# A change to a kernel

A Trainium2 kernel in raw Bass. Each change is traced through the code before it is run; then its result is given, and at the end why.

## The inputs

From the reference program:

~~~python
kernel_name = 'mk_recurrent_d1_jaxref_r4_06ed44'
~~~

The reference program's inputs, by name, type and shape:

~~~text
L0_attn_x: float32 [2, 4096, 256]
L0_attn_wq: float32 [256, 256]
L0_attn_bq: float32 [256]
L0_attn_wk: float32 [256, 256]
L0_attn_bk: float32 [256]
L0_attn_wv: float32 [256, 256]
L0_attn_bv: float32 [256]
L0_attn_wo: float32 [256, 256]
L0_attn_bo: float32 [256]
L0_attn_dw_w: float32 [256, 1, 3]
L0_attn_dw_b: float32 [256]
L0_attn_pw_w: float32 [192, 256]
L0_attn_pw_b: float32 [192]
L0_attn_rel_scale: float32 []
L0_ffn_Wr: float32 [8, 256]
L0_ffn_br: float32 [8]
L0_ffn_Wl1: float32 [8, 256, 1024]
L0_ffn_bl1: float32 [8, 1024]
L0_ffn_Wl2: float32 [8, 512, 256]
L0_ffn_bl2: float32 [8, 256]
L0_ffn_biases_N: float32 [8]
~~~

## The kernel

This version passes the check below. Parts that the changes do not touch are left out, as marked.

~~~python
import math
from contextlib import ExitStack
import concourse.bass as bass
import numpy as np
from concourse import mybir
P = 128
F32 = mybir.dt.float32
BF16 = mybir.dt.bfloat16
I32 = mybir.dt.int32
U32 = mybir.dt.uint32
ACT = mybir.ActivationFunctionType
ALU = mybir.AluOpType
AX = mybir.AxisListType
ds = bass.ds
BATCH, SEQ, D = 2, 4096, 256
TOKENS = BATCH * SEQ
TILES = TOKENS // P
KC = D // P
HEADS, SAMPLES = 16, 12
DH = D // HEADS
HR = HEADS * SAMPLES
# ... lines 22 to 24 left out
EXPERTS, HID, TOPK = 8, 512, 2
NB = 3
HC = HID // P
# ... lines 28 to 34 stand in the diff
HIGH = SLOTS // LOW
LISTED = TOPK * TILES
# ... lines 37 to 39 left out
BAND_SLOTS = 4
MOE_SLOTS = 8
W1_SLOTS = 3
ROW_SLOTS = 10
# ... lines 44 to 46 left out
GSLOTS = 4
# ... lines 48 to 53 left out
HSLOTS = 4
LAG = 2
BLOCKS = 4
RB = SAMPLES // BLOCKS
# ... lines 58 to 63 left out
HALF_PAIRS = PAIRS // 2
SUB = 32
# ... lines 66 to 73 left out
SKEYS = SUB + 2 * REACH - 1
# ... lines 75 to 97 left out
FREE_SLOT, FREE_SLOTS = 5, 5
PARTS_AT = MID_F // KC - FREE_SLOT * PAIRS
# ... lines 100 to 118 stand in the diff
    return ap[:, None, :].broadcast_to([P, RB, BQ])
def sample_at(x):
    return RB * (x % BLOCKS) + x // BLOCKS
class StepBuffers:
    def __init__(self, mid, slope):
        def at(first, *shape):
# ... lines 125 to 132 left out
        self.base = at(BASE_AT, BLOCKS, TH)
# ... lines 134 to 136 left out
        self.xsT = at(XST_AT, KC, PAIR)
# ... lines 138 to 144 left out
    def low_end(self, act, rel_low):
        return act.activation(self.base.rearrange("p b (g h) -> p g b h", h=HPAIRS), self.slope[:, :, 0:BLOCKS], ACT.Identity,
                              bias=rel_low[:, 0:1])
    def high_ends(self, act, rel_low):
        act.activation(self.last4.rearrange("p b (g h) -> p g b h", h=HPAIRS), self.slope[:, :, KNOTS - BLOCKS:], ACT.Identity,
                       bias=rel_low[:, 0:1])
# ... lines 151 to 161 left out
    def product(self, V, i, slot):
        rows = self.bend.rearrange("p j t -> p (j t)")
# ... lines 164 to 169 left out
    def __init__(self, eng, sem, base=0):
        self.eng, self.sem, self.base, self.n = eng, sem, base, 0
# ... lines 172 to 179 left out
def front_block(nc, io, dram, keep):
    with ExitStack() as ctx:
        def sb(name, shape, dt=F32):
            return ctx.enter_context(nc.sbuf_tensor(name, shape, dt))
# ... lines 184 to 200 left out
        prod, biased = per_token(slope_mem, 0), per_token(slope_mem, 1)
# ... lines 202 to 217 left out
        count = prod
        upto = biased
        rank = is_top
        zero_te = sb("zero_te", [P, TILES])
        total = sb("total", [P, EXPERTS])
        below = sb("below", [P, P])
# ... lines 224 to 234 stand in the diff
        slot_i = sb("slot_i", [P, TOPK, TILES], U32)
        high_part = sb("high_part", [P, TOPK, TILES], U32)
        slot_low = sb("slot_low", [P, TOPK * TILES])
        slot_high = sb("slot_high", [P, TOPK * TILES])
        list_row = high_part[:].rearrange("p k t -> p (k t)")
# ... lines 240 to 245 left out
        base = sb("base", [P, SEQ // P])
# ... lines 247 to 260 left out
        pCount = ps("pCount", [P, 2 * EXPERTS])
# ... lines 262 to 269 left out
        consts = sem("consts")
# ... lines 271 to 319 left out
        TAIL = VROWS - TOKENS - REACH
# ... lines 321 to 327 stand in the diff
            return REACH + n * GTOK + n // GROUPS_PER_SEQ
        def base_of(n, a):
            c = n % GROUPS_PER_SEQ * GROUP + a
            return base[:, c:c + 1]
        def x_in(n):
            return x_slots[n % ROWS_AHEAD].rearrange("p (a c) -> p a c", a=GROUP)
        def rows_of(n):
# ... lines 335 to 340 stand in the diff
        def _(sp):
            def load_x(n):
                sp.dma_start(x_in(n), io["x"][rows_of(n), :].rearrange("(a p) c -> p a c", p=P)).then_inc(
# ... lines 344 to 354 left out
                sp.dma_start(bass.AP(dram["S"].tensor, (n * GROUP + a) * S_TILE, [[S_ROW, P], [4 * S_BLOCK, HALVES], [1, S_ROW]]),
                             Sx[:, a]).then_inc(sx_stored[a], 16)
# ... lines 357 to 432 left out
        def _(pool):
# ... lines 434 to 436 left out
            nc.gpsimd.affine_select(out=keep["ident"][:], in_=keep["ident"][:], compare_op=ALU.not_equal, fill=1.0,
                                    base=0, pattern=[[-1, P]], channel_multiplier=1).then_inc(zeros_set, 1)
            for row, rows in ((0, REACH), (REACH + TOKENS, TAIL)):
                pool.dma_start(dram["v"][row:row + rows, :], zeros[0:rows, :]).then_inc(pads_set, 16)
            nc.gpsimd.memset(ones[:], 1.0).then_inc(consts, 1)
            pool.wait_ge(consts, 1)
            nc.gpsimd.affine_select(out=below[:], in_=ones[:], compare_op=ALU.is_gt, fill=0.0, base=0,
# ... lines 444 to 450 stand in the diff
            nc.gpsimd.iota(token_i[:].rearrange("p (k t) -> p k t", k=TOPK), pattern=[[0, TOPK], [P, TILES]], base=-TOKENS,
                           channel_multiplier=1).then_inc(consts, 1)
            pool.wait_ge(consts, CONSTS)
            pool.dma_start(dram["list"].rearrange("(p n) o -> p (n o)", p=P), spare_i[:]).then_inc(list_set, 16)
            pool.dma_start(dram["moe"][TOKENS:, :].rearrange("(s p) c -> p s c", p=P), zeros[:, None, :].broadcast_to([P, 2, D])).then_inc(pads_set, 16)
            pool.dma_start(dram["xn"][TOKENS:, 0:D].rearrange("(s p) c -> p s c", p=P), zeros[:, None, :].broadcast_to([P, 2, D])).then_inc(pads_set, 16)
            pool.dma_start(dram["xn"][TOKENS:, D:].rearrange("(s p) c -> p s c", p=P),
                           zeros[:, None, 0:EXPERTS].broadcast_to([P, 2, EXPERTS])).then_inc(pads_set, 16)
            pool.wait_ge(gates_ready, 1)
            for q in range(4):
                some = slice(q * TILES // 4, (q + 1) * TILES // 4)
                pool.dma_start(dram["xn"][0:TOKENS].rearrange("(t p) c -> p t c", p=P)[:, some, D:], scores[:, some]).then_inc(gates_stored, 16)
# ... lines 463 to 469 left out
            def first_w1():
# ... lines 471 to 478 stand in the diff
                if q == 2:
                    first_w1()
            scatter(range(LISTED - 8, LISTED))
            pool.wait_ge(scattered, 16 * LISTED)
# ... lines 483 to 495 left out
        def _(act):
# ... lines 497 to 519 left out
            def evacuate_k(m):
                for c in range(KC):
                    act.wait_ge(qk_done, 2 * KC * m + c + 1)
                    nc.scalar.activation(kT[:, c, kcol(m):kcol(m) + GTOK], pQK[:, c], ACT.Identity,
                                         bias=bqk_col[:, KC + c:KC + c + 1]).then_inc(qk_ready, 1)
            def evacuate_q(m):
                act.wait_ge(qk_done, 2 * KC * (m + 1))
                for c in range(KC):
                    nc.scalar.activation(qT[:, c, qcol(m):qcol(m) + GTOK], pQK[:, c], ACT.Identity,
                                         bias=bqk_col[:, c:c + 1]).then_inc(qk_ready, 1)
# ... lines 530 to 731 left out
        def _(dve):
# ... lines 733 to 735 left out
            def per_tile(ap):
                return ap[:, None, :].broadcast_to(TE)
# ... lines 738 to 830 left out
            def gate_values():
# ... lines 832 to 836 left out
                V.tensor_tensor(scores[:], scores[:], per_expert(top[:]), ALU.mult).then_inc(gates_ready, 1)
            def count_rows():
                for e in range(EXPERTS):
                    ins = V.tensor_tensor_scan(upto[:, :, e], count[:, :, e], zero_te[:], 0.0, ALU.add, ALU.add)
                chain(ins)
                V.tensor_copy(total[:], upto[:, TILES - 1, :]).then_inc(totals_ready, 1)
# ... lines 843 to 872 stand in the diff
            def open_products(some):
# ... lines 874 to 952 left out
            V.tensor_copy(tile_row[:], keep["tile_exp"][:])
# ... lines 954 to 995 left out
            V.tensor_scalar(keep["inv"][:], list_f[:], float(TOKENS), None, ALU.add).then_inc(tokens_known, 1)
# ... lines 997 to 1000 left out
def mix_block(nc, io, dram, keep):
    with ExitStack() as ctx:
        def sb(name, shape, dt=F32):
            return ctx.enter_context(nc.sbuf_tensor(name, shape, dt))
# ... lines 1005 to 1009 left out
        assert W2_F == MOE_SLOTS * UNIT_F and W1_F == 2 * LATE_F and W1_AT + LATE_F + ROW_SLOTS * UNIT_F <= SHARED_F
        shared, w2, w1, xs = keep["shared"], keep["w2"], keep["w1"], keep["xs"]
# ... lines 1012 to 1018 stand in the diff
        step_at = keep["step"]
        slope, bend, posT, score = step_at.slope, step_at.bend, step_at.posT, step_at.score
        base, last4, tail4, offset = step_at.base, step_at.last4, step_at.tail4, step_at.offset
# ... lines 1022 to 1028 stand in the diff
        b1, rel_low, rel_fall, shift = keep["b1"], keep["rel_low"], keep["rel_fall"], keep["shift"]
        b2 = sb("b2", [NB, EXPERTS, D], BF16)
        bo = sb("bo", [NB, D], BF16)
# ... lines 1032 to 1035 left out
        sums = parts.rearrange("p j (a r b s h) -> p j a r b s h", a=GROUP, r=RB, b=WBLOCKS, h=HEADS)[:, :, :, 0, :, 0]
        wgt = sb("wgt", [P, GROUP, KEYS, HEADS])
# ... lines 1038 to 1044 stand in the diff
        pY = ps("pY", [P, 2, D])
        pBT = ps("pBT", [P, SUBS, P])
        pO = ps("pO", [P, 2, D])
        pT = [[pBT, pX[:].rearrange("p k (i n) -> p (k i) n", n=P)],
              [pA[:, 2 * c:2 * c + 2].rearrange("p k (i n) -> p (k i) n", n=P) for c in range(KC)]]
        pV = [pB[:, 2 * u] for u in range(2)]
        pJ = [pY[:, 0], pO[:, 0]]
        w1_loaded, w2_loaded, xs_loaded = keep["w1_loaded"], keep["w2_loaded"], keep["xs_loaded"]
        wo_loaded = sem("wo_loaded")
        consts = sem("mix_consts")
        go = sem("go3")
# ... lines 1056 to 1058 left out
        a_done = sem("a_done")
        b_done = sem("b_done")
        a_ready = sem("a_ready")
        b_ready = sem("b_ready")
        hid_ready = sem("hid_ready")
        y_done = sem("y_done")
        ys_ready = sem("ys_ready")
        ys_stored = [sem(f"ys_stored{u}") for u in range(2)]
# ... lines 1067 to 1077 left out
        v_loaded = [sem(f"v_loaded{f}") for f in range(BAND_SLOTS)]
# ... lines 1079 to 1084 left out
        gate_taken = sem("gate_taken")
# ... lines 1086 to 1091 left out
        moe_ready = sem("moe_ready")
        out_ready = sem("out_ready")
# ... lines 1094 to 1103 stand in the diff
                eng.wait_ge(stored, count)
        def keys_of(n, e):
# ... lines 1106 to 1108 left out
        LAST = STEPS - 1
# ... lines 1110 to 1118 left out
        def _(sp):
# ... lines 1120 to 1137 left out
            def tile_in(n):
                f = n % BAND_SLOTS
                if n < BAND_SLOTS:
                    sp.wait_ge(zeroed, 2 if f < 2 else 3)
                else:
                    sp.wait_ge(pv_done, n - BAND_SLOTS + 1)
                if n < BAND_SLOTS:
                    for e in range(2):
                        sp.dma_start(slot_v(f)[e:ROWS:2, :, e * HALF:(e + 1) * HALF], keys_of(n, e)).then_inc(v_loaded[f], 16)
                if n // GROUP < BY_SP:
                    sp.wait_ge(w_stored, 16 * (n // GROUP + 1))
                else:
                    sp.wait_ge(end_w_stored, 16 * (n // GROUP - BY_SP + 1))
                for s in range(SUBS):
                    sp.dma_start(band[s:P:SUBS, f], band_of(n, s)).then_inc(band_loaded[f], 16)
            front_over(sp)
            sp.dma_start(b2[:], dram["bias"][:, :, 0:D]).then_inc(b_loaded, 16)
            sp.dma_start(wo[:], io["w_oT"].rearrange("(k p) n -> p k n", p=P)).then_inc(wo_loaded, 16)
            sp.dma_start(bo[:], dram["bias"][:, 0, D:]).then_inc(wo_loaded, 16)
            sp.dma_start(bv[:], io["b_v"].rearrange("(k p) -> p k", p=P), allow_slow_non_contiguous=True).then_inc(wo_loaded, 16)
# ... lines 1158 to 1164 left out
            with sp.Fori(STEPS - BY_SP + 1, BY_SP - 1) as it:
                store_weights(it)
# ... lines 1167 to 1206 stand in the diff
                    pool.sem_inc(go, 1)
                    load_xs(n + 2, u)
                if n >= LAG + 1:
                    take_y(n - LAG - 1, 1 - u)
            for n in range(LAG):
                pair_io(n, n % 2, first=n == 0, left=SLOT_PAIRS - n)
            front_over(pool)
            load_w1(LAG + 1)
            nc.gpsimd.memset(wgt[:], 0.0).then_inc(zeroed, 1)
# ... lines 1216 to 1222 stand in the diff
            def load_moe(k):
                if k >= MOE_SLOTS:
                    pool.wait_ge(out_ready, k - MOE_SLOTS + 1)
                    pool.sem_inc(go, 1)
                pool.dma_start(moe[:, k % MOE_SLOTS], unit_rows(dram["moe"], k)).then_inc(moe_loaded[k % MOE_SLOTS], 16)
            def store_unit(k):
                pool.wait_ge(out_ready, k + 1)
                pool.sem_inc(go, 1)
                pool.dma_start(unit_rows(io["out"], k), proj[:, k % ROW_SLOTS], accum_op=ALU.add).then_inc(out_stored[k % ROW_SLOTS], 16)
            def store_tile(t):
                pool.wait_ge(out_ready, LAST + t % GROUP + 1)
                pool.sem_inc(go, 1)
                pool.dma_start(io["out"][t * P:(t + 1) * P, :], proj[:, LAST % ROW_SLOTS, t % GROUP], accum_op=ALU.add).then_inc(
                    out_stored[LAST % ROW_SLOTS], 16)
            def store_weights(group):
                pool.wait_ge(w_ready, group + 1)
                pool.sem_inc(go, 1)
# ... lines 1240 to 1243 left out
            def reload_slope(it):
# ... lines 1245 to 1247 left out
                pool.sem_inc(go, 1)
                for to, rows in keep["slopes_in"](it):
                    pool.dma_start(to, rows).then_inc(end_s_loaded, 16)
                pool.dma_start(posn.rearrange("p (a c) -> p a c", a=GROUP), pos_in(it)).then_inc(end_posn_loaded, 16)
# ... lines 1252 to 1258 stand in the diff
            pool.wait_ge(filled, 16 * STEPS)
            unit = 0
            for it in range(BY_SP, STEPS):
                for place in range(len(PLACES) - 1):
                    for k in range(UNITS_AT[it - BY_SP + 1].get(place, 0)):
# ... lines 1264 to 1282 left out
        def _(act):
            def evacuate_x(n):
# ... lines 1285 to 1312 stand in the diff
                last = n == SLOT_PAIRS - 1
# ... lines 1314 to 1320 stand in the diff
            def evacuate_band(t, c):
# ... lines 1322 to 1324 left out
                nc.scalar.activation(bandT[0:ROWS, t % 2, c * SUBS:(c + 1) * SUBS], pT[t % 2][c][0:ROWS], ACT.Identity).then_inc(bt_ready, 1)
# ... lines 1326 to 1332 left out
            def load_v(n):
                f = n % BAND_SLOTS
                act.wait_ge(pv_done, n - BAND_SLOTS + 1)
                for e in range(2):
                    act.dma_start(slot_v(f)[e:ROWS:2, :, e * HALF:(e + 1) * HALF], keys_of(n, e)).then_inc(v_loaded[f], 16)
            def evacuate_proj(t):
                k = t // GROUP
# ... lines 1340 to 1346 stand in the diff
            def prepare(it):
# ... lines 1348 to 1352 left out
                step_at.turn(nc.scalar, posn, shift).then_inc(posT_ready, 1)
# ... lines 1354 to 1361 left out
            def exponent(it):
                act.wait_ge(shift_ready, it + 1)
                if not (isinstance(it, int) and it == 0):
# ... lines 1365 to 1367 left out
            def gate_unit(k):
                act.wait_ge(moe_loaded[k % MOE_SLOTS], 16 * (k // MOE_SLOTS + 1))
# ... lines 1370 to 1376 stand in the diff
                    take_expert(n + 1, 1 - u)
                if n >= LAG:
                    evacuate_y(n - LAG, u, n // 2 - 1)
# ... lines 1380 to 1395 left out
            for t in range(TILES + 1):
# ... lines 1397 to 1407 left out
                if t in END_GATE_AT:
                    gate_unit(END_GATE_AT.index(t))
                if t in END_PREPARE_AT:
                    prepare(STEPS - len(END_PREPARE_AT) + END_PREPARE_AT.index(t))
        @block.tensor
        def _(pe):
            eye = keep["ident"]
# ... lines 1415 to 1437 stand in the diff
                pe.wait_ge(band_loaded[j], 16 * SUBS * i + 16 * SUBS)
                for c in range(KC):
                    if not (isinstance(t, int) and t < 2):
# ... lines 1441 to 1445 left out
            def times_v(t, j, i):
# ... lines 1447 to 1451 left out
                for c in range(KC):
                    for s in range(SUBS):
                        for w in range(SUBS):
                            q = c * SUBS + w
                            col = c * P + s * SUB
                            mm = nc.tensor.matmul(pV[u][2 * DH * w:2 * DH * (w + 1), col:col + SUB],
                                                  slot_v(j)[0:ROWS, s].rearrange("p (j q) -> p q j", q=HPAIRS)[:, q],
                                                  bandT[0:ROWS, u, q, s:P:SUBS], start=True, stop=True)
                mm.then_inc(pv_done, 1)
            def project(t, u):
                pe.wait_ge(outT_ready, t + 1)
                if not (isinstance(t, int) and t < 2):
                    pe.wait_ge(pj_ready, t - 1)
# ... lines 1465 to 1494 stand in the diff
                period(n)
            pe.wait_ge(consts, 1)
            pe.wait_ge(w2_loaded, 16 * HC)
            pe.wait_ge(b_loaded, 16)
            for n in range(LAG, SLOT_PAIRS):
                period(n)
            pe.wait_ge(a_ready, SLOT_PAIRS)
            pe.wait_ge(b_ready, SLOT_PAIRS)
            pe.wait_ge(xsT_ready, SLOT_PAIRS)
# ... lines 1504 to 1510 stand in the diff
                    t = i * GROUP + j
                    if not (first and j == 0 or last and j == GROUP - 1):
                        transpose_band(t + 1, (j + 1) % GROUP, i + (j + 1) // GROUP)
                    times_v(t, j, i)
                    if first and j == 1:
                        pe.wait_ge(ys_ready, SLOT_PAIRS)
# ... lines 1517 to 1522 left out
            project(TILES - 1, 1)
        @block.vector
        def _(dve):
            V = nc.vector
            V.memset(ones3[:], 1.0).then_inc(consts, 1)
# ... lines 1528 to 1534 stand in the diff
                dve.wait_ge(leaned, it + 1)
                step_at.bends(V).then_inc(s_used, 1)
            def products(it, some):
                if 0 in some:
                    dve.wait_ge(s_used, it + 1)
                    dve.wait_ge(posT_ready, it + 1)
                for i in some:
                    ins = step_at.product(V, i, i)
                return ins
# ... lines 1544 to 1569 left out
            def normalise(chain):
                both = prob.rearrange("p (g s h) -> p g s h", s=WSUB, h=HEADS)
                half = parts[:, 0, 0:HALF_PAIRS]
                rows = half.rearrange("p (a r q) -> p a r q", a=GROUP, r=RB)
# ... lines 1574 to 1685 left out
def build(nc, io):
    dram = {
        "xn": nc.dram_tensor("xn_rows", [TOKENS + SPARE, XROW], F32).ap(),
        "S": nc.dram_tensor("S_rows", [TILES, S_TILE], F32).ap(),
        "v": nc.dram_tensor("v_rows", [VROWS, D], F32).ap(),
        "pos": nc.dram_tensor("pos_rows", [TOKENS, HR], F32).ap(),
        "moe": nc.dram_tensor("moe_rows", [TOKENS + SPARE, D], F32).ap(),
        "list": nc.dram_tensor("slot_list", [SLOTS, 1], I32).ap(),
        "bias": nc.dram_tensor("bias_parts", [NB, EXPERTS, 2 * D], BF16).ap(),
        "band": nc.dram_tensor("band_rows", [TOKENS, BAND], F32).ap(),
    }
    with ExitStack() as ctx:
        def sb(name, shape, dt=F32):
            return ctx.enter_context(nc.sbuf_tensor(name, shape, dt))
# ... lines 1700 to 1706 stand in the diff
            "rel": sb("rel", [P, 1]),
            "rel_low": sb("rel_low", [P, 1]),
            "rel_fall": sb("rel_fall", [P, 1]),
            "shift": sb("shift", [P, BLOCKS]),
# ... lines 1711 to 1716 left out
                     bass.AP(dram["S"].tensor, it * GROUP * S_TILE + (q * 2 + f) * S_BLOCK,
                             [[S_PITCH, SUB], [S_TILE, GROUP], [1, KNOTS * HPAIRS]])) for q in range(SUBS) for f in range(2)]
# ... lines 1719 to 1726 left out
        keep["w2_loaded"] = ctx.enter_context(nc.semaphore("w2_loaded"))
# ... lines 1728 to 1741 left out
def kernel(**inputs):
# ... lines 1743 to 1769 left out
    io = {k: nc.dram_tensor(f"in_{k}", v.shape, F32, kind="ExternalInput").ap() for k, v in arrays.items()}
    io["out"] = nc.dram_tensor("out", (TOKENS, D), F32, kind="ExternalOutput").ap()
# ... lines 1772 to 1774 left out
~~~

## The check

Each version is built for the chip and then run in the instruction-level simulator with its race detector on. The run must end, and the outputs must be finite and agree with the reference within bounds. A version can fail by a data race, a semaphore race, a deadlock, NaN or inf, wrong values, a read of memory that it has not written, or a refusal by the build. The simulator fills memory that was never written with NaN and refuses most reads of bytes that still belong to an earlier tile. The race detector takes semaphore waits and drains, with what follows from them, as order. Queue order serves between TensorE's matmuls and transposes, except in the row-tile case below; on another engine it does not order a compute instruction's write after an earlier compute instruction's read, whatever the distance. It also counts as data races, when nothing orders them, two engines on one PSUM bank and 32-partition quadrant, reads included; two matmuls from different row tiles of one tiling mode into one bank and quadrant; and two Pool instructions in which different Q7 cores both read or both write the same 16 partitions, the cores being counted from each operand's start partition. A wait on an engine's compute instruction covers its earlier compute instructions. Most reads of SBUF or PSUM bytes last written under another tensor's name are refused, padding included.

## Change 1, to the kernel above

~~~diff
--- before.py
+++ after.py
@@ -28,7 +28,11 @@
 GROUP = 4
 GTOK = GROUP * P
 GROUPS_PER_SEQ = SEQ // GTOK
-SLOT_PAIRS = TOKENS * TOPK // (2 * P) + EXPERTS - 1
+HALF_SLOTS = TOKENS * TOPK // P + EXPERTS - 1
+WHOLE_PAIRS = (TOKENS * TOPK // P - EXPERTS) // 2
+SPLIT_PAIRS = (HALF_SLOTS - 2 * WHOLE_PAIRS + 1) // 2
+SLOT_PAIRS = WHOLE_PAIRS + SPLIT_PAIRS
+RUN, SPLIT_AT = 8, 4
 PAIR = 2 * P
 SLOTS = SLOT_PAIRS * PAIR
 LOW = P
@@ -100,19 +104,31 @@
 OPENING_FROM = 9
 EARLY_W2 = SEQ // (EXPERTS * D)
 PLACES = ("half products", "products", "half scores", "scores", "weights 0", "weights 1", "weights 2", "weights 3", "end")
-GATES_AT = ((0, 2, 3, 4, 6, 7), (0, 2, 3, 5, 6, 8), (1, 2, 4, 5, 7), (0, 1, 3, 4, 6, 7), (0, 2, 3, 5, 6, 8), (0, 2, 4, 5, 6),
-            (0, 1, 2, 4, 6, 7), (0, 1, 3, 4, 6, 7), (0, 2, 3, 5, 6, 8), (1, 2, 4, 5, 7), (0, 1, 3, 4, 6, 7), (0, 2, 3, 4, 6, 8), (0, 2))
-EXPONENT_AFTER = (0, 6, 12, 17, 23, 29, 35, 40, 46, 52, 57, 63, 69)
-PREPARE_AFTER = (3, 8, 14, 20, 26, 31, 37, 43, 48, 54, 60, 66)
-END_EXPONENT_AT = (6, 24, 42)
-END_PREPARE_AT = (1, 14)
-END_GATE_AT = (5, 9, 13, 17, 22, 25, 29, 33, 37, 41, 45, 49, 53, 56, 58, 60)
-UNITS_AT = ({}, {}, {2: 1, 4: 1, 6: 1}, {0: 1, 2: 1, 4: 1, 6: 1}, {4: 1, 6: 1, 7: 1})
+W1_USES = [(n, s) for n in range(SLOT_PAIRS) for s in range(2 if n % (RUN + 1) == SPLIT_AT and n < SLOT_PAIRS - 1 else 1)]
+FIRST_USE = [sum(m < n for m, s in W1_USES) for n in range(SLOT_PAIRS + 1)]
+GATES_AT = ((1, 2, 3, 5, 6), (0, 1, 2, 4, 6, 7), (0, 1, 3, 4, 6, 7), (0, 2, 3, 5, 6), (0, 1, 2, 4, 6, 7), (0, 1, 3, 4, 6, 7),
+            (0, 2, 3, 5, 6, 8), (1, 2, 4, 5, 7), (0, 1, 3, 4, 6, 7), (0, 2, 3, 5, 6, 8), (0, 2, 4, 5, 7), (0, 1, 3, 4, 6, 7))
+EXPONENT_AFTER = (0, 6, 12, 17, 23, 28, 34, 40, 45, 51, 57, 62)
+PREPARE_AFTER = (2, 8, 14, 19, 25, 31, 36, 42, 48, 53, 59, 65)
+END_EXPONENT_AT = (2, 18, 35, 50)
+END_PREPARE_AT = (9, 26)
+END_GATE_AT = (8, 11, 14, 17, 21, 25, 29, 33, 37, 41, 45, 49, 53, 56, 58, 60)
+UNITS_AT = ({}, {6: 1, 8: 1}, {0: 1, 2: 1, 4: 1, 6: 1}, {0: 1, 2: 1, 5: 1}, {})
 def anchors():
     step = np.arange(SAMPLES, dtype=np.float32) * np.float32(1.0 / (SAMPLES - 1))
     a = np.float32(-RHO) * (np.float32(1) - step) + np.float32(RHO) * step
     a[-1] = RHO
     return [float(v) for v in a]
+def is_split(n):
+    return n % (RUN + 1) == SPLIT_AT
+def halves(n):
+    return 1 if n == SLOT_PAIRS - 1 else 2
+def uses_of(n):
+    return range(FIRST_USE[n], FIRST_USE[n + 1])
+def w1_slot(use):
+    return use if use < 2 else (0, 2, 1)[(use - 2) % W1_SLOTS]
+def w1_loads(use):
+    return sum(w1_slot(m) == w1_slot(use) for m in range(use + 1))
 def in_rows(ap):
     return ap.rearrange("p (r q) -> p r q", r=RB)
 def each_row(ap):
@@ -224,11 +240,15 @@
         ones = sb("ones", [P, P])
         rows_i = sb("rows_i", [P, EXPERTS], I32)
         rows = sb("rows", [P, EXPERTS])
+        odd_i = sb("odd_i", [P, EXPERTS], I32)
         ends = sb("ends", [P, EXPERTS])
         start = sb("start", [P, EXPERTS])
         slot = sb("slot", [P, TOPK, TILES])
-        tile_row = sb("tile_row", [1, SLOT_PAIRS])
-        tile_exp = sb("tile_exp", [1, SLOT_PAIRS])
+        tile_row = sb("tile_row", [1, HIGH])
+        tile_exp = sb("tile_exp", [1, HIGH])
+        odd = sb("odd", [P, EXPERTS])
+        odds = sb("odds", [P, EXPERTS])
+        jump = sb("jump", [P, EXPERTS])
         list_f = sb("list_f", [P, HIGH])
         spare_i = sb("spare_i", [P, HIGH], I32)
         token_i = sb("token_i", [P, TOPK * TILES], I32)
@@ -321,7 +341,7 @@
         HALVES = SUBS // 2
         WEIGHTS = 16 * 7
         ROUTE_WEIGHTS = WEIGHTS + 16 * 5
-        CONSTS = 8
+        CONSTS = 11
         def qcol(n):
             return n * GTOK + 2 * (n // GROUPS_PER_SEQ) + 1
         def kcol(n):
@@ -335,6 +355,8 @@
             return slice(n * GTOK, (n + 1) * GTOK)
         block = keep["block"]
         step = keep["step"]
+        assert SLOT_PAIRS == (RUN + 1) * (SPLIT_PAIRS - 1) + SPLIT_AT + 1 and HALF_SLOTS == 2 * SLOT_PAIRS - 1
+        assert RUN == 8 and WHOLE_PAIRS == RUN * (SPLIT_PAIRS - 1) + SPLIT_AT and 2 * SPLIT_AT + 2 * WHOLE_PAIRS == 2 * RUN * SPLIT_PAIRS
         assert XST_AT <= SEQ + 2 and FREE_SLOTS * PAIRS <= SEQ + 2 and PARTS_AT >= XST_AT + KC * PAIR + 3 * TH
         assert PARTS_AT + (PARTS + 1) * PAIRS + 2 * KC * P <= MID_F
         @block.sync
@@ -444,7 +466,13 @@
                                     pattern=[[1, P]], channel_multiplier=-1).then_inc(consts, 1)
             nc.gpsimd.iota(rows_i[:], pattern=[[-1, EXPERTS]], base=EXPERTS, channel_multiplier=0).then_inc(consts, 1)
             nc.gpsimd.iota(base_i[:], pattern=[[P, SEQ // P]], base=0, channel_multiplier=1).then_inc(consts, 1)
-            nc.gpsimd.iota(keep["tile_exp"][:], pattern=[[PAIR, SLOT_PAIRS]], base=0, channel_multiplier=0).then_inc(consts, 1)
+            first, step_h = 2 * SPLIT_AT, 2 * (RUN + 1)
+            nc.gpsimd.iota(keep["tile_exp"][:, 0:first], pattern=[[P, first]], base=0, channel_multiplier=0).then_inc(consts, 1)
+            nc.gpsimd.iota(keep["tile_exp"][:, first + 2:].rearrange("o (m r) -> o m r", r=step_h)[:, :, 0:2 * RUN],
+                           pattern=[[2 * RUN * P, SPLIT_PAIRS - 1], [P, 2 * RUN]], base=first * P, channel_multiplier=0).then_inc(consts, 1)
+            nc.gpsimd.iota(keep["tile_exp"][:, first:HIGH - 2].rearrange("o (m r) -> o m r", r=step_h)[:, :, 0:2],
+                           pattern=[[PAIR, SPLIT_PAIRS - 1], [P, 2]], base=WHOLE_PAIRS * PAIR, channel_multiplier=0).then_inc(consts, 1)
+            nc.gpsimd.iota(keep["tile_exp"][:, HIGH - 2:], pattern=[[P, 2]], base=(SLOT_PAIRS - 1) * PAIR, channel_multiplier=0).then_inc(consts, 1)
             nc.gpsimd.iota(head_i[:], pattern=[[0, 1]], base=0, channel_multiplier=1).then_inc(consts, 1)
             nc.gpsimd.iota(spare_i[:].rearrange("p (n s) -> p n s", s=2), pattern=[[0, HIGH // 2], [P, 2]], base=0,
                            channel_multiplier=1).then_inc(consts, 1)
@@ -471,8 +499,8 @@
                 pool.wait_ge(experts_known, 1)
                 pool.wait_ge(s_done, EARLY_FROM * GROUP)
                 for n in range(2):
-                    e = pool.value_load(keep["tile_exp"][0:1, n:n + 1], min_val=0, max_val=EXPERTS - 1)
-                    pool.dma_start(keep["w1"][:, n], io["w_l1"][ds(e, 1), :, :].rearrange("o (k p) n -> p (o k) n", p=P)).then_inc(
+                    e = pool.value_load(keep["tile_exp"][0:1, 2 * n:2 * n + 1], min_val=0, max_val=EXPERTS - 1)
+                    pool.dma_start(keep["w1"][:, 1 - n], io["w_l1"][ds(e, 1), :, :].rearrange("o (k p) n -> p (o k) n", p=P)).then_inc(
                         keep["w1_loaded"][n], 16)
             for q in range(4):
                 scatter(range(q * LISTED // 4, min((q + 1) * LISTED // 4, LISTED - 8)))
@@ -843,30 +871,52 @@
                 chain(V.tensor_tensor(rank, upto, count, ALU.subtract))
             def find_slots():
                 dve.wait_ge(prefix_ready, 1)
-                chain(V.tensor_scalar(rows_i[:], pCount[:, EXPERTS:2 * EXPERTS], float(PAIR - 1), None, ALU.add))
-                shift = PAIR.bit_length() - 1
-                chain(V.tensor_scalar(rows_i[:], rows_i[:], shift, shift, ALU.logical_shift_right, ALU.logical_shift_left))
+                half = P.bit_length() - 1
+                chain(V.tensor_scalar(rows_i[:], pCount[:, EXPERTS:2 * EXPERTS], float(P - 1), None, ALU.add))
+                chain(V.tensor_scalar(odd_i[:], rows_i[:], half, 1, ALU.logical_shift_right, ALU.bitwise_and))
+                chain(V.tensor_scalar(rows_i[:], rows_i[:], half + 1, half + 1, ALU.logical_shift_right, ALU.logical_shift_left))
+                V.tensor_copy(odd[:], odd_i[:])
                 chain(V.tensor_copy(rows[:], rows_i[:]))
+                V.tensor_tensor_scan(odds[:], odd[:], zero_te[:, 0:EXPERTS], 0.0, ALU.add, ALU.add)
                 chain(V.tensor_tensor_scan(ends[:], rows[:], zero_te[:, 0:EXPERTS], 0.0, ALU.add, ALU.add))
-                chain(V.tensor_tensor(start[:], ends[:], rows[:], ALU.subtract))
-                chain(V.tensor_tensor(start[:], start[:], pCount[:, 0:EXPERTS], ALU.add))
+                V.tensor_tensor(start[:], ends[:], rows[:], ALU.subtract)
+                chain(V.tensor_tensor(jump[:], odds[:], odd[:], ALU.subtract))
+                V.tensor_tensor(start[:], start[:], pCount[:, 0:EXPERTS], ALU.add)
+                chain(V.scalar_tensor_tensor(jump[:], jump[:], float(P), ends[:], ALU.mult, ALU.subtract))
+                chain(V.tensor_scalar(jump[:], jump[:], ends[:, EXPERTS - 1:EXPERTS], None, ALU.add))
                 chain(V.tensor_tensor(rank, rank, per_tile(start[:]), ALU.add))
+                chain(V.tensor_tensor(prod, rank, per_tile(ends[:]), ALU.is_ge))
+                chain(V.tensor_tensor(prod, prod, per_tile(jump[:]), ALU.mult))
+                chain(V.tensor_tensor(rank, rank, prod, ALU.add))
                 for k in range(TOPK):
                     chain(V.tensor_tensor(prod, rank, chosen[k], ALU.mult))
                     chain(V.tensor_reduce(slot[:, k], prod, AX.X, ALU.add))
-                chain(V.tensor_copy(slot_i[:], slot[:]))
-                shift = LOW.bit_length() - 1
-                chain(V.tensor_scalar(high_part[:], slot_i[:], shift, None, ALU.logical_shift_right))
-                chain(V.tensor_copy(slot_high[:], high_part[:].rearrange("p k t -> p (k t)")))
+                part = high_part[:].rearrange("p k t -> p (k t)")
+                run, place = list_f[:, 0:LISTED], slot[:].rearrange("p k t -> p (k t)")
+                lead = 2 * (RUN - SPLIT_AT)
+                chain(V.tensor_scalar(slot_i[:], slot[:], float(lead * P), None, ALU.add))
+                chain(V.tensor_scalar(high_part[:], slot_i[:], half + 4, None, ALU.logical_shift_right))
+                chain(V.tensor_copy(run, part))
+                chain(V.tensor_scalar(high_part[:], slot_i[:], half + 1, RUN - 1, ALU.logical_shift_right, ALU.bitwise_and))
+                chain(V.tensor_copy(place, part))
+                chain(V.tensor_scalar(high_part[:], slot_i[:], half, None, ALU.logical_shift_right))
+                chain(V.tensor_copy(slot_high[:], part))
                 chain(V.tensor_scalar(slot_i[:], slot_i[:], LOW - 1, None, ALU.bitwise_and))
-                chain(V.tensor_copy(slot_low[:], slot_i[:].rearrange("p k t -> p (k t)")))
+                V.tensor_copy(slot_low[:], slot_i[:].rearrange("p k t -> p (k t)"))
+                chain(V.tensor_scalar(place, place, float(2 * RUN), float(-2 * RUN * SPLIT_PAIRS), ALU.mult, ALU.add))
+                chain(V.scalar_tensor_tensor(place, run, float(SPLIT_PAIRS), place, ALU.is_ge, ALU.mult))
+                chain(V.scalar_tensor_tensor(place, run, 2.0, place, ALU.mult, ALU.add))
+                chain(V.scalar_tensor_tensor(slot_high[:], slot_high[:], float(-lead), place, ALU.add, ALU.add))
                 V.scalar_tensor_tensor(list_row, slot_low[:], float(HIGH), slot_high[:],
                                        ALU.mult, ALU.add).then_inc(list_rows, 1)
             def experts_of_pairs():
-                chain(V.tensor_scalar(tile_exp[:], tile_row[:], ends[0:1, 0:1], None, ALU.is_ge))
-                for e in range(1, EXPERTS - 1):
-                    chain(V.scalar_tensor_tensor(tile_exp[:], tile_row[:], ends[0:1, e:e + 1], tile_exp[:],
-                                                 ALU.is_ge, ALU.add))
+                whole = ends[0:1, EXPERTS - 1:EXPERTS]
+                V.tensor_scalar(odds[:], odds[:], float(P), ends[:, EXPERTS - 1:EXPERTS], ALU.mult, ALU.add)
+                chain(V.tensor_scalar(tile_exp[:], tile_row[:], whole, -float(EXPERTS - 1), ALU.is_ge, ALU.mult))
+                for e in range(EXPERTS - 1):
+                    for up_to in (ends, odds):
+                        chain(V.scalar_tensor_tensor(tile_exp[:], tile_row[:], up_to[0:1, e:e + 1], tile_exp[:],
+                                                     ALU.is_ge, ALU.add))
                 V.tensor_copy(keep["tile_exp"][:], tile_exp[:]).then_inc(experts_known, 1)
             opening = Chain(dve, first_chain)
             at, up = FREE_SLOT, FREE_SLOT + 2
@@ -1012,7 +1062,7 @@
         hid = shared[:, HID_AT:HID_AT + HID_F].rearrange("p (h c n) -> p h c n", h=HSLOTS, c=HC)
         act_a = shared[:, ACT_AT:ACT_AT + ACT_F].rearrange("p (u c n) -> p u c n", u=2, c=HC)
         ys = shared[:, YS_AT:YS_AT + YS_F].rearrange("p (u s c) -> p u s c", u=2, s=2)
-        ys_last = act_a[:, 1, 0:2]
+        ys_last = act_a[:, SLOT_PAIRS % 2, 0:2]
         moe = shared[:, 0:W2_F].rearrange("p (k a c) -> p k a c", k=MOE_SLOTS, a=GROUP)
         late_v = shared[:, W1_AT:W1_AT + LATE_F].rearrange("p (u s c) -> p u s c", u=2, s=SUBS)
         proj = shared[:, W1_AT + LATE_F:W1_AT + LATE_F + ROW_SLOTS * UNIT_F].rearrange("p (k a c) -> p k a c", k=ROW_SLOTS, a=GROUP)
@@ -1022,7 +1072,7 @@
         xsT, smax, mass, parts, prob, outT = step_at.xsT, step_at.smax, step_at.mass, step_at.parts, step_at.prob, step_at.outT
         gslope = sb("gslope", [P, KNOTS + 2, TH])
         ones3 = sb("ones3", [NB, P], BF16)
-        b1sel = sb("b1sel", [P, 2, 2 * HC])
+        b1sel = sb("b1sel", [P, 2, 2, 2 * HC])
         gsel = sb("gsel", [P, GSLOTS, 2])
         wo = sb("wo", [P, KC, D])
         bv = sb("bv", [P, KC])
@@ -1038,7 +1088,7 @@
         band = sb("band", [P, BAND_SLOTS, BAND])
         bandT = sb("bandT", [P, 2, HPAIRS, P])
         v = sb("vk", [P, 2, SUBS, D])
-        w1_slots = [w1[:, 0], w1[:, 1], bandT[:].rearrange("p u q n -> p (u q n)").rearrange("p (k n) -> p k n", k=KC)]
+        w1_slots = [w1[:, 1], w1[:, 0], bandT[:].rearrange("p u q n -> p (u q n)").rearrange("p (k n) -> p k n", k=KC)]
         pX = ps("pX", [P, KC, PAIR])
         pA = ps("pA", [P, HC, PAIR])
         pB = ps("pB", [P, HC, PAIR])
@@ -1094,10 +1144,8 @@
         out_stored = [sem(f"out_stored{u}") for u in range(ROW_SLOTS)]
         chain_sem = sem("attn_chain")
         block = keep["block"]
-        def w1_slot(n):
-            return n if n < 2 else (0, 2, 1)[(n - 2) % W1_SLOTS]
-        def w1_loads(n):
-            return sum(w1_slot(m) == w1_slot(n) for m in range(n + 1))
+        def ys_total(u):
+            return 16 * sum(halves(n) for n in range(SLOT_PAIRS) if n % 2 == u)
         def front_over(eng):
             eng.wait_ge(keep["front_pos_ready"], STEPS)
             for stored, count in keep["front_stored"]:
@@ -1167,40 +1215,49 @@
                 load_pos(it + 1)
                 reload_slope(it + 3)
                 fill_out(it)
+            for n in range(BAND_SLOTS):
+                tile_in(n)
             store_weights(BY_SP - 1)
             load_pos(BY_SP)
             reload_slope(BY_SP + 2)
-            for n in range(TILES):
+            for n in range(BAND_SLOTS, TILES):
                 tile_in(n)
         @block.gpsimd
         def _(pool):
             def load_xs(n, u):
-                for s in range(2):
+                for s in range(halves(n)):
                     nc.gpsimd.indirect_dma_start(
                         out=xs[:, u, s], out_offset=None, in_=dram["xn"],
                         in_offset=bass.IndirectOffsetOnAxis(ap=keep["inv"][:, 2 * n + s:2 * n + s + 1], axis=0)).then_inc(
                             xs_loaded[u], 16)
             def expert(n):
                 return pool.value_load(keep["tile_exp"][0:1, ds(n, 1)], min_val=0, max_val=EXPERTS - 1)
-            def load_w1(n):
-                pool.dma_start(w1_slots[w1_slot(n)], io["w_l1"][ds(expert(n), 1), :, :].rearrange("o (k p) n -> p (o k) n", p=P)).then_inc(
-                    w1_loaded[w1_slot(n)], 16)
+            def load_w1(use):
+                n, s = W1_USES[use]
+                pool.dma_start(w1_slots[w1_slot(use)], io["w_l1"][ds(expert(2 * n + s), 1), :, :].rearrange("o (k p) n -> p (o k) n", p=P)).then_inc(
+                    w1_loaded[w1_slot(use)], 16)
+            def buffer_free(use):
+                return {2: 1, 4: 2}.get(use, use - 2)
+            def loads_in(n):
+                done = [k for k in range(1, SLOT_PAIRS)]
+                return [use for use in range(2, len(W1_USES)) if use != LAG + 1 and
+                        n == min(k for k in done if FIRST_USE[k] >= buffer_free(use))]
             def take_y(n, u):
                 pool.wait_ge(ys_ready, n + 1)
                 if n > 0:
                     pool.wait_ge(ys_stored[1 - u], 32 * ((n + 1) // 2))
                 pool.sem_inc(go, 1)
-                for s in range(2):
+                for s in range(halves(n)):
                     nc.gpsimd.indirect_dma_start(
                         out=dram["moe"], out_offset=bass.IndirectOffsetOnAxis(ap=keep["inv"][:, 2 * n + s:2 * n + s + 1], axis=0),
                         in_=ys_last[:, s] if n == SLOT_PAIRS - 1 else ys[:, u, s], in_offset=None,
                         compute_op=ALU.add).then_inc(ys_stored[u], 16)
             def pair_io(n, u, first=False, left=SLOT_PAIRS):
-                ahead = n + 1 if n < LAG else n + 2
-                if not first and ahead < SLOT_PAIRS:
-                    pool.wait_ge(b_done, n)
+                if not first and loads_in(n):
+                    pool.wait_ge(b_done, FIRST_USE[n])
                     pool.sem_inc(go, 1)
-                    load_w1(ahead)
+                    for use in loads_in(n):
+                        load_w1(use)
                 if left > 2:
                     pool.wait_ge(xsT_done, n + 1)
                     pool.wait_ge(gate_taken, n + 1)
@@ -1216,7 +1273,7 @@
             nc.gpsimd.memset(v[:], 0.0).then_inc(zeroed, 1)
             for n in range(LAG, SLOT_PAIRS):
                 pair_io(n, n % 2, first=False, left=SLOT_PAIRS - n)
-            pool.wait_ge(b_done, SLOT_PAIRS - 1)
+            pool.wait_ge(b_done, FIRST_USE[SLOT_PAIRS - 1])
             pool.sem_inc(go, 1)
             nc.gpsimd.memset(late_v, 0.0).then_inc(zeroed, 1)
             pair_io(SLOT_PAIRS, SLOT_PAIRS % 2, left=0)
@@ -1252,7 +1309,7 @@
             for n in range(SLOT_PAIRS - LAG, SLOT_PAIRS):
                 take_y(n, n % 2)
             for u in range(2):
-                pool.wait_ge(ys_stored[u], 32 * ((SLOT_PAIRS + 1 - u) // 2))
+                pool.wait_ge(ys_stored[u], ys_total(u))
             pool.sem_inc(go, 1)
             for k in range(MOE_AHEAD):
                 load_moe(k)
@@ -1285,28 +1342,38 @@
                 act.wait_ge(xsT_done, n + 1)
                 nc.scalar.activation(xsT[:], pX[:], ACT.Identity).then_inc(xsT_ready, 1)
             def take_expert(n, u):
-                e = act.value_load(keep["tile_exp"][0:1, ds(n, 1)], min_val=0, max_val=EXPERTS - 1)
+                parts_of = range(halves(n)) if is_split(n) else range(1)
+                e = [act.value_load(keep["tile_exp"][0:1, 2 * n + s:2 * n + s + 1], min_val=0, max_val=EXPERTS - 1) for s in parts_of]
                 act.wait_ge(xsT_done, n + 1)
-                if not (isinstance(n, int) and n < 2):
+                if n >= 2:
                     act.wait_ge(b_ready, n - 1)
-                if not (isinstance(n, int) and n < GSLOTS):
+                if n >= GSLOTS:
                     act.wait_ge(ys_ready, n - GSLOTS + 1)
-                nc.scalar.activation(b1sel[:, u].unsqueeze(1), b1[:, ds(e, 1)], ACT.Identity)
-                nc.scalar.activation(gsel[:, n % GSLOTS], xs[:, u, :, ds(D + e, 1)], ACT.Identity).then_inc(gate_taken, 1)
-            def silu(n, u, pair):
+                for s in parts_of:
+                    rows = slice(s, s + 1) if is_split(n) else slice(0, 2)
+                    nc.scalar.activation(b1sel[:, u, s].unsqueeze(1), b1[:, ds(e[s], 1)], ACT.Identity)
+                    ins = nc.scalar.activation(gsel[:, n % GSLOTS, rows], xs[:, u, rows, ds(D + e[s], 1)], ACT.Identity)
+                ins.then_inc(gate_taken, 1)
+            def cols_of(n, part):
+                return slice(part * P, (part + 1) * P) if is_split(n) else slice(0, PAIR)
+            def silu(n, u):
                 act.wait_ge(gate_taken, n + 1)
-                act.wait_ge(a_done, n + 1)
-                if not (isinstance(n, int) and n < 2):
+                if n >= 2:
                     act.wait_ge(hid_ready, n - 1)
-                for c in range(HC):
-                    ins = nc.scalar.activation(act_a[:, u, c], pA[:, c], ACT.Silu, bias=b1sel[:, u, c:c + 1])
+                for part, use in enumerate(uses_of(n)):
+                    act.wait_ge(a_done, use + 1)
+                    for c in range(HC):
+                        ins = nc.scalar.activation(act_a[:, u, c, cols_of(n, part)], pA[:, c, cols_of(n, part)], ACT.Silu,
+                                                   bias=b1sel[:, u, part, c:c + 1])
                 ins.then_inc(a_ready, 1)
             def evacuate_b(n, h, u):
-                act.wait_ge(b_done, n + 1)
-                if not (isinstance(n, int) and n < HSLOTS):
+                if n >= HSLOTS:
                     act.wait_ge(y_done, n - HSLOTS + 1)
-                for c in range(HC):
-                    ins = nc.scalar.activation(hid[:, h, c], pB[:, c], ACT.Identity, bias=b1sel[:, u, HC + c:HC + c + 1])
+                for part, use in enumerate(uses_of(n)):
+                    act.wait_ge(b_done, use + 1)
+                    for c in range(HC):
+                        ins = nc.scalar.activation(hid[:, h, c, cols_of(n, part)], pB[:, c, cols_of(n, part)], ACT.Identity,
+                                                   bias=b1sel[:, u, part, HC + c:HC + c + 1])
                 ins.then_inc(b_ready, 1)
             def evacuate_y(n, u, pair):
                 act.wait_ge(y_done, n + 1)
@@ -1314,7 +1381,7 @@
                 if n >= 2 and not last:
                     act.wait_ge(ys_stored[u], 32 * pair)
                 act.wait_ge(gate_taken, n + 1)
-                for s in range(2):
+                for s in range(halves(n)):
                     to = ys_last[:, s] if last else ys[:, u, s]
                     ins = nc.scalar.activation(to, pY[:, s], ACT.Identity, scale=gsel[:, n % GSLOTS, s:s + 1])
                 ins.then_inc(ys_ready, 1)
@@ -1340,7 +1407,7 @@
                 act.wait_ge(pj_done, t + 1)
                 if k == ROW_SLOTS - 2 and t % GROUP == 0:
                     for u in range(2):
-                        act.wait_ge(ys_stored[u], 32 * ((SLOT_PAIRS + 1 - u) // 2))
+                        act.wait_ge(ys_stored[u], ys_total(u))
                 if k >= ROW_SLOTS and t % GROUP == 0:
                     act.wait_ge(out_stored[k % ROW_SLOTS], 16 * (k // ROW_SLOTS))
                 nc.scalar.activation(proj[:, k % ROW_SLOTS, t % GROUP], pJ[t % 2], ACT.Identity).then_inc(pj_ready, 1)
@@ -1370,7 +1437,7 @@
                 nc.scalar.activation(moe[:, k % MOE_SLOTS], moe[:, k % MOE_SLOTS], ACT.Silu).then_inc(moe_ready, 1)
             def period(n):
                 u = n % 2
-                silu(n, u, n // 2)
+                silu(n, u)
                 evacuate_b(n, n % HSLOTS, u)
                 if n + 1 < SLOT_PAIRS:
                     evacuate_x(n + 1)
@@ -1415,23 +1482,23 @@
             def expert(n):
                 return pe.value_load(keep["tile_exp"][0:1, ds(n, 1)], min_val=0, max_val=EXPERTS - 1)
             def transpose_x(n, u, pair):
-                pe.wait_ge(xs_loaded[u], 32 * pair + 32)
+                pe.wait_ge(xs_loaded[u], 32 * pair + 16 * halves(n))
                 if not (isinstance(n, int) and n == 0):
                     pe.wait_ge(xsT_ready, n)
-                for s in range(2):
+                for s in range(halves(n)):
                     for k in range(KC):
                         tr = nc.tensor.transpose(pX[:, k, s * P:(s + 1) * P], xs[:, u, s, k * P:(k + 1) * P], eye[:])
                 tr.then_inc(xsT_done, 1)
-            def times_w1(dst, n, o):
+            def times_w1(dst, use, o, cols):
                 for c in range(HC):
                     for k in range(KC):
-                        mm = nc.tensor.matmul(dst[:, c], w1_slots[w1_slot(n)][:, k, o * HID + c * P:o * HID + (c + 1) * P], xsT[:, k],
-                                              start=(k == 0), stop=(k == KC - 1))
+                        mm = nc.tensor.matmul(dst[:, c, cols], w1_slots[w1_slot(use)][:, k, o * HID + c * P:o * HID + (c + 1) * P],
+                                              xsT[:, k, cols], start=(k == 0), stop=(k == KC - 1))
                 return mm
-            def times_w2(e, h, u, s):
+            def times_w2(e, h, s, closes):
                 for c in range(HC):
                     mm = nc.tensor.matmul(pY[:, s], hid[:, h, c, s * P:(s + 1) * P], w2[:, c, ds(e * D, D)],
-                                          start=False, stop=(s == 1 and c == HC - 1))
+                                          start=False, stop=(closes and c == HC - 1))
                 return mm
             def transpose_band(t, j, i):
                 u = j % 2
@@ -1465,30 +1532,36 @@
                 for c in range(KC):
                     nc.tensor.matmul(pJ[u], outT[:, u, c], wo[:, c], start=(c == 0), stop=False)
                 nc.tensor.matmul(pJ[u], ones3[:], bo[:], start=False, stop=True).then_inc(pj_done, 1)
-            def products(n, h, u):
-                e = expert(n)
+            def products(n, h):
+                e = [expert(2 * n + s) for s in (range(halves(n)) if is_split(n) else range(1))]
                 pe.wait_ge(hid_ready, n + 1)
-                if not (isinstance(n, int) and n == 0):
+                if n > 0:
                     pe.wait_ge(ys_ready, n)
-                nc.tensor.matmul(pY[:], ones3[:], b2[:, ds(e, 1)].broadcast_to([NB, 2, D]), start=True, stop=False)
-                for s in range(2):
-                    mm = times_w2(e, h, u, s)
+                if is_split(n):
+                    for s in range(halves(n)):
+                        nc.tensor.matmul(pY[:, s], ones3[:], b2[:, ds(e[s], 1)], start=True, stop=False)
+                        mm = times_w2(e[s], h, s, True)
+                else:
+                    nc.tensor.matmul(pY[:], ones3[:], b2[:, ds(e[0], 1)].broadcast_to([NB, 2, D]), start=True, stop=False)
+                    for s in range(2):
+                        mm = times_w2(e[0], h, s, s == 1)
                 mm.then_inc(y_done, 1)
             def period(n):
                 u, pair = n % 2, n // 2
-                first = n == 0
-                pe.wait_ge(w1_loaded[w1_slot(n)], 16 * w1_loads(n))
                 pe.wait_ge(xsT_ready, n + 1)
-                if not first:
-                    pe.wait_ge(a_ready, n)
-                times_w1(pA, n, 0).then_inc(a_done, 1)
-                if not first:
-                    pe.wait_ge(b_ready, n)
-                times_w1(pB, n, 1).then_inc(b_done, 1)
+                for part, use in enumerate(uses_of(n)):
+                    cols = slice(part * P, (part + 1) * P) if is_split(n) else slice(0, PAIR)
+                    pe.wait_ge(w1_loaded[w1_slot(use)], 16 * w1_loads(use))
+                    if n > 0:
+                        pe.wait_ge(a_ready, n)
+                    times_w1(pA, use, 0, cols).then_inc(a_done, 1)
+                    if n > 0:
+                        pe.wait_ge(b_ready, n)
+                    times_w1(pB, use, 1, cols).then_inc(b_done, 1)
                 if n < SLOT_PAIRS - 1:
                     transpose_x(n + 1, 1 - u, pair + u)
                 if n >= LAG:
-                    products(n - LAG, (n - LAG) % HSLOTS, u)
+                    products(n - LAG, (n - LAG) % HSLOTS)
             pe.wait_ge(keep["front_s_ready"], TILES)
             transpose_x(0, 0, 0)
             for n in range(LAG):
@@ -1504,7 +1577,7 @@
             for t in range(2):
                 n = SLOT_PAIRS - LAG + t
                 transpose_band(t, t, 0)
-                products(n, n % HSLOTS, n % 2)
+                products(n, n % HSLOTS)
             pe.wait_ge(wo_loaded, 48)
             def four_tiles(i, first=False, last=False):
                 for j in range(GROUP):
@@ -1528,7 +1601,8 @@
             def gate_hidden(n, h):
                 dve.wait_ge(a_ready, n + 1)
                 dve.wait_ge(b_ready, n + 1)
-                V.tensor_tensor(hid[:, h], hid[:, h], act_a[:, h % 2], ALU.mult).then_inc(hid_ready, 1)
+                here = hid[:, h, :, 0:halves(n) * P]
+                V.tensor_tensor(here, here, act_a[:, h % 2, :, 0:halves(n) * P], ALU.mult).then_inc(hid_ready, 1)
             def by_sample(ap):
                 return ap.rearrange("p (a x h) -> p a x h", a=GROUP, x=SAMPLES)
             def bends(it):
@@ -1700,7 +1774,7 @@
         keep = {
             "ident": sb("ident", [P, P]),
             "inv": sb("token_of", [P, HIGH], U32),
-            "tile_exp": sb("tile_exp_i", [1, SLOT_PAIRS], I32),
+            "tile_exp": sb("tile_exp_i", [1, HIGH], I32),
             "slope": sb("slope", [P, GROUP * 2 * KNOTS * HPAIRS]),
             "pos": sb("pos_pair", [P, 2 * PAIRS]),
             "b1": sb("b1", [P, EXPERTS, 2 * HC]),
~~~

### Trace

1. Hunks in order.
- Constants: SLOT_PAIRS becomes WHOLE_PAIRS + SPLIT_PAIRS, with RUN 8 and SPLIT_AT 4.
- Schedule tables, `W1_USES`, `FIRST_USE`, and the helpers `is_split`, `halves`, `uses_of`, `w1_slot`, `w1_loads`.
- Front tensors `odd_i`, `odd`, `odds`, `jump`; `tile_row`/`tile_exp` of HIGH entries. CONSTS 11, asserts, four iotas for one.
- `first_w1`: expert index 2n, buffer 1-n.
- `find_slots` and `experts_of_pairs`: new slot arithmetic.
- Mix block: `ys_last`, `b1sel` [P,2,2,2*HC], `w1_slots` order, `ys_total`.
- SP: four `tile_in` calls moved ahead of `store_weights(BY_SP - 1)`.
- Pool: `load_xs`, `load_w1`, `loads_in`, `take_y`, `pair_io`, b_done counts.
- ACT: `take_expert`, `silu`, `evacuate_b`, `evacuate_y` by part. PE: `transpose_x`, `times_w1`, `times_w2`, `products`, `period`. DVE: `gate_hidden` on `halves(n) * P` columns.

2. Sizes. TOKENS*TOPK/P = 128, so HALF_SLOTS = 135, WHOLE_PAIRS = 60, SPLIT_PAIRS = 8, SLOT_PAIRS = 68, HIGH = 136. Asserts: 9*7+5 = 68; 135 = 2*68-1; 60 = 8*7+4; 8+120 = 128. All hold. Split pairs are 4, 13, 22, 31, 40, 49, 58, 67, the last with one half. `W1_USES` has 75 entries. GATES_AT sums to 5+6+6+5+6+6+6+5+6+6+5+6 = 68, as needed.

3. Iotas. Entries 0..7; 10+18m..25+18m for m = 0..6 (up to 133); 8+18m and 9+18m; 134 and 135. Every entry is written once. `[:, 10:]` is 126 = 7*18 long. Three more increments take CONSTS from 8 to 11.

4. Does the slot arithmetic match the iotas? For virtual half h < 120, the run is (h+8)>>4 and slot_high = h + 2*run: 7 gives 7, 8 gives 10, 119 gives 133. For h = 120+j, run = 8 and slot_high = 8 + j + 16*(j>>1): 8, 9, 26, and 134 for j = 14. They agree. `jump` = 128*(odds - odd) - ends + ends[7] moves a row beyond the even halves to its odd half. Unchained writes of `odd`, `odds`, `start` and `slot_low` each have a later `chain` before their reader. In `experts_of_pairs`, -7 plus seven `ends` hits leaves the count of `odds` hits, 0..7. The values close.

5. W1 buffers. `w1_slot` runs 0, 1, 0, 2, 1, 0, 2, ... Use 2 needs b_done 1 and use 4 needs 2; later ones need use-2. F[4] = 4, F[5] = 6. `loads_in(3)` gives use 5, `loads_in(4)` use 6, `loads_in(5)` uses 7 and 8. Each is issued before its pair and after the buffer's former reader. `first_w1` writes w1[:, 1-n], matching the swapped `w1_slots`. Use 73 is the last in w1[:, 0]; the late_v memset waits for b_done F[67] = 74, covering uses 0..73.

6. Last pair, n = 67, u = 1: xs wait 32*33+16 = 1072, matching 33 full loads and a half. `ys_last` is act_a[:, 0], last read by `gate_hidden(66)`, before y_done 68. `ys_total` gives 1088 and 1072. These counts close.

7. Split `products`: pY is one 2 KiB bank. `start=True` for s = 1 clears the written-bits of the bank, but the s = 0 group is finished and its data stay; the Trainium skill's PSUM page says that only bits are cleared. No loss.

8. Does the moved `tile_in` deadlock? It waits for zeroed 3, hence b_done 74, and for w_stored 16. Steps 0..11 hold all gates. If BY_SP is 12 (its line is left out; UNITS_AT's five entries suggest it), weights 11 come later and no printed wait shows a cycle.

9. Now pA in a split pair, n = 4, uses 4 and 5. PE `period`:
- part 0: `pe.wait_ge(a_ready, n)` = 4, then `times_w1(pA, use, 0, cols).then_inc(a_done, 1)` on columns 0..127 of each c, a_done = 5; then pB, b_done = 5.
- part 1: `w1_loaded` for use 5 (loaded in `pair_io(3)`), again `pe.wait_ge(a_ready, 4)`, already met, then pA columns 128..255.

ACT `silu(4)`: part 0 does `act.wait_ge(a_done, 5)` and reads `pA[:, c, 0:128]` for c = 0..3; part 1 waits for 6. `ins.then_inc(a_ready, 1)` fires once, after both parts, giving 5.

10. Do the two halves fall in different banks? pA is [P, HC, PAIR] fp32 with HC = 4: 1 KiB per c, so c = 0,1 share one bank and c = 2,3 the next. Columns 0..127 and 128..255 of one c are in one bank, over all 128 partitions. Different bytes do not help: the Trainium skill's PSUM page says any two engines on one bank and quadrant at once collide, disjoint columns included.

11. Is there another order between ACT's part 0 reads and PE's part 1 writes? Between them PE waits for `w1_loaded` (pool's load, gated by b_done 3), `a_ready` 4 and, for pB, `b_ready` 4. None follows from `silu(4)` part 0. ACT waits for a_done 5 only, which precedes the part 1 matmuls. The part 0 pB matmuls delay PE in time but are no order. In the old `period`, one a_done and one a_ready per pair alternated the engines. Here the second group of a pair has lost that alternation, so the pair of accesses is unordered on every schedule.

12. pB does the same: `evacuate_b(4)` part 0 waits for b_done 5 and reads pB columns 0..127. It follows `silu(4)` part 1, hence a_done 6, but the part 1 pB matmuls are issued just after that a_done. They are unordered with the read too.

13. A second place: `take_y` issues both halves' accumulating scatters into dram["moe"] with no wait between them. In a split pair the halves can belong to two experts, and a token that chose both would be accumulated twice in flight. The DMA page of the Trainium skill says such an update can be lost. This depends on the routing and comes later than step 9.

14. Weighing. Routing arithmetic, buffer rotation and the short last pair close. The pA bank shared by PE's part 1 writes and ACT's part 0 reads stays open; it is met first at pair 4 and does not depend on the data. pB and the scatter follow. The forecast is a data race by PSUM bank conflict.

Verdict before the run: it fails with a data race (chance of passing: 4 in 100).

### Result

The version failed with a data race.

~~~text
PsumBankConflict: PSUM bank conflict (core 0): Activation READ(pA) and the earlier PE WRITE(pA) both use PSUM bank 1, partitions 0-31, and nothing orders them: the earlier instruction is PE instruction #2682 and engine Activation is only synchronized with PE instructions through #2672.
Prior Instruction I-13755 :  PE Matmult out=[dt.float32@pA_set+128:[[1024, 128], [1, 128]]] in=[dt.float32@mid_set+4032:[[16392, 128], [1, 128]], dt.float32@expert_mem_set+11296:[[20576, 128], [1, 128]]] start_tensor_calc=False stop_tensor_calc=True tile_size=(128, 128) tile_position=(0, 0) 
Current Instruction I-9211 : ACT Activation wait:S[a_done]>=5 out=[dt.float32@expert_mem_set+17504:[[20576, 128], [1, 128]]] in=[dt.float32@pA_set:[[1024, 128], [1, 128]], dt.float32@b1sel_set:[[32, 128], [1, 1]], 1, 0] func=ActivationFunctionType.Silu 
~~~

## Trying a fix

Steps 9 to 11 found it: `silu(4)`, released by `a_done` 5 (PE #2672), reads `pA` while part 1's #2682 writes `pA` +128 in bank 1. ACT must await both parts. The patch also mends steps 12 (`pB`) and 13 (the scatters).

~~~diff
--- before.py
+++ after.py
@@ -1249,4 +1249,7 @@
                 pool.sem_inc(go, 1)
                 for s in range(halves(n)):
+                    if s and is_split(n):
+                        pool.wait_ge(ys_stored[u], 32 * (n // 2) + 16)
+                        pool.sem_inc(go, 1)
                     nc.gpsimd.indirect_dma_start(
                         out=dram["moe"], out_offset=bass.IndirectOffsetOnAxis(ap=keep["inv"][:, 2 * n + s:2 * n + s + 1], axis=0),
@@ -1362,5 +1365,5 @@
                     act.wait_ge(hid_ready, n - 1)
                 for part, use in enumerate(uses_of(n)):
-                    act.wait_ge(a_done, use + 1)
+                    act.wait_ge(a_done, FIRST_USE[n + 1])
                     for c in range(HC):
                         ins = nc.scalar.activation(act_a[:, u, c, cols_of(n, part)], pA[:, c, cols_of(n, part)], ACT.Silu,
@@ -1371,5 +1374,5 @@
                     act.wait_ge(y_done, n - HSLOTS + 1)
                 for part, use in enumerate(uses_of(n)):
-                    act.wait_ge(b_done, use + 1)
+                    act.wait_ge(b_done, FIRST_USE[n + 1])
                     for c in range(HC):
                         ins = nc.scalar.activation(hid[:, h, c, cols_of(n, part)], pB[:, c, cols_of(n, part)], ACT.Identity,
~~~

For pair 4, ACT now waits for `a_done` 6 and `b_done` 6, after every write of the pair; PE's part 1 needs only `a_ready` 4, `b_ready` 4 and use 5, loaded in `pair_io(3)`, so no cycle forms. The scatter wait counts full earlier pairs plus one half: 80 for pair 4. The remaining risk is a fault hidden in the tail, chiefly the moved `tile_in` calls, whose neighbours are partly left out. Chance of passing: 80 in 100.

The patched version passed the check.

The pass bears out the cause, and the patch cures it: ACT now waits for both parts, which gives up reading part 0 while PE fills part 1. The `pB` and scatter hunks were not run alone, so no run shows that either is needed, and the patched version was not run on a chip. The forecast's "needs only" leaves out `pe.wait_ge(xsT_ready, n + 1)`; `evacuate_x(4)` supplies it before `silu(4)`, so still no cycle forms.

## Why change 1 failed

The deciding rule, in the check's text and the PSUM page that step 10 cites, is that two engines on one bank and quadrant need an order even at disjoint columns. Before the change, one `a_done` and one `a_ready` per pair made PE and ACT alternate on `pA`. By the PSUM page, overlap on trn2 raises `PSUM_COLLISION` and the colliding reads mostly return wrong data; no chip run shows whether the accesses meet in time.

The trace in hindsight. The forecast before the first run was right, and steps 9 to 11 decided it.

Step 12's `pB` conflict is not in the message, but the patch orders it too. Step 13's scatter hazard follows from the DMA page; no run showed it. The patched version closes it by a wait on the first half's `ys_stored` before the second half's scatter.

Step 8 inferred BY_SP = 12, likely but resting on a left-out line. The patched version keeps the moved `tile_in` calls and its run ends, so the doubt about a deadlock there is settled for the simulator.

To carry over. When one PSUM fill per round is split into parts with a completion count each, check whether the parts share a bank and 32-partition quadrant. If they do, the reads of one part must be ordered against the writes of the next: for example, the reader waits for the last part, or it hands each part back and the writer waits for that.
